# A change to a kernel

A Trainium2 kernel in raw Bass. Each change is traced through the code before it is run; then its result is given, and at the end why.

## The inputs

From the reference program:

~~~python
kernel_name = 'mk_gnn_preln_d1_gnn_r8_3d1fe4'
_drawn_inputs = setup_inputs
def setup_inputs(seed: int=0):
    np.random.seed(seed)
    _w = jnp.asarray
    def _rec_inputs():
        import jax
        import jax.numpy as jnp
        _gk = jax.random.key(seed)
        x = -0.0002117 + 1 * jax.random.normal(jax.random.fold_in(_gk, 1), (12500, 256), jnp.float32)
        src = jax.random.randint(jax.random.fold_in(_gk, 2), (200000,), 0, 12500, jnp.int32)
        dst = jax.random.randint(jax.random.fold_in(_gk, 3), (200000,), 0, 12500, jnp.int32)
        _o = jnp.argsort(dst, stable=True)
        src = src[_o]
        dst = dst[_o]
        return (x, src, dst)
    x, src, dst = _rec_inputs()
    def _L0_gnn_setup():
        import jax, jax.numpy as jnp
        import numpy as np
        N = 12500
        D = 256
        E = 37500
        BN_EPS = 1e-05
        def _batchnorm(x, gamma, beta):
            mean = jnp.mean(x, axis=0)
            var = jnp.var(x, axis=0)
            return (x - mean) * jax.lax.rsqrt(var + BN_EPS) * gamma + beta
        key = jax.random.key(seed)
        ks = jax.random.split(key, 8)
        h = jax.random.normal(ks[0], (N, D), dtype=jnp.float32)
        edge_index = jax.random.randint(ks[1], (2, E), 0, N, dtype=jnp.int64)
        W1 = jax.random.normal(ks[2], (D, 2 * D), dtype=jnp.float32) / np.sqrt(D)
        b1 = jnp.zeros((2 * D,), dtype=jnp.float32)
        g1 = jnp.ones((2 * D,), dtype=jnp.float32)
        bt1 = jnp.zeros((2 * D,), dtype=jnp.float32)
        W2 = jax.random.normal(ks[3], (2 * D, D), dtype=jnp.float32) / np.sqrt(2 * D)
        b2 = jnp.zeros((D,), dtype=jnp.float32)
        g2 = jnp.ones((D,), dtype=jnp.float32)
        bt2 = jnp.zeros((D,), dtype=jnp.float32)
        eps_gin = jnp.zeros((), dtype=jnp.float32)
        return {'h': h, 'edge_index': edge_index, 'W1': W1, 'b1': b1, 'g1': g1, 'bt1': bt1, 'W2': W2, 'b2': b2, 'g2': g2, 'bt2': bt2, 'eps_gin': eps_gin}
    _L0_gnn_all = _L0_gnn_setup()
    _L0_gnn_in = {k: v for k, v in _L0_gnn_all.items() if k in ('W1', 'b1', 'g1', 'bt1', 'W2', 'b2', 'g2', 'bt2', 'eps_gin')}
    del _L0_gnn_all
    return {'x': x, 'src': src, 'dst': dst, 'L0_gnn_W1': _L0_gnn_in['W1'], 'L0_gnn_b1': _L0_gnn_in['b1'], 'L0_gnn_g1': _L0_gnn_in['g1'], 'L0_gnn_bt1': _L0_gnn_in['bt1'], 'L0_gnn_W2': _L0_gnn_in['W2'], 'L0_gnn_b2': _L0_gnn_in['b2'], 'L0_gnn_g2': _L0_gnn_in['g2'], 'L0_gnn_bt2': _L0_gnn_in['bt2'], 'L0_gnn_eps_gin': _L0_gnn_in['eps_gin']}
def setup_inputs(seed=0):
    import zlib
    import numpy as np
    out = dict(_drawn_inputs(seed))
    spreads = {'L0_gnn_b1': (0.0, 0.8),
     'L0_gnn_g1': (1.0, 0.2),
     'L0_gnn_bt1': (0.0, 0.302),
     'L0_gnn_b2': (0.0, 0.8),
     'L0_gnn_g2': (1.0, 0.2),
     'L0_gnn_bt2': (0.0, 0.1)}
    factors = {}
    for name, (base, spread) in spreads.items():
        noise = np.random.default_rng([zlib.crc32(name.encode()), seed]).standard_normal(out[name].shape)
        drawn = base * np.exp(spread * noise) if base else spread * noise
        out[name] = jnp.asarray(drawn.astype(out[name].dtype))
    for name, factor in factors.items():
        out[name] = (out[name] * factor).astype(out[name].dtype)
    return out
~~~

## The kernel

This version passes the check below. Parts that the changes do not touch are left out, as marked.

~~~python
import concourse.bass as bass
from concourse import mybir
from contextlib import ExitStack
P = 128
D = 256
F = 512
# ... lines 7 to 12 stand in the diff
LN_EPS = BN_EPS = 1e-5
BANK = 512
Q = 4
QN = Q * P
XU = 8
XW = Q * D
X_FIRST = 7
X_EARLY = 16
def ceil(a, b):
    return -(-a // b)
def build(nc, x, src, dst, W1, b1, g1, bt1, W2, b2, g2, bt2, eps_gin, out):
    f32, i32 = mybir.dt.float32, mybir.dt.int32
    ALU = mybir.AluOpType
    ACT = mybir.ActivationFunctionType
    X = mybir.AxisListType.X
    N, E = x.shape[0], src.shape[0]
    NI = ceil(E, P * SLOTS)
# ... lines 30 to 38 stand in the diff
    REDGE = E % P
    NZ = NT * P + W
    GW = max(w for w in range(1, BANK + 1) if N % w == 0)
    NW = N // GW
# ... lines 43 to 70 stand in the diff
        tab_i = [work[:, n * EB * P:(n + 1) * EB * P].bitcast(i32).rearrange("p (b e) -> p b e", e=P) for n in (0, 1)]
        tab_f = [work[:, (2 + n) * EB * P:(3 + n) * EB * P].rearrange("p (b e) -> p b e", e=P) for n in (0, 1)]
        piece = [once[:, sum(ONCE[:n]):sum(ONCE[:n + 1])] for n in range(len(ONCE))]
        g_row, g_h = work[:, 0:D], work[:, D:2 * D]
        g_sel = work[:, 2 * D:2 * D + GW]
        g_iota = work[:, 1024:1024 + GW]
        g_dst = work[:, 1600:1601]
        g_stat, g_mv, g_nb = work[:, 1610:1616], work[:, 1620:1622], work[:, 1624:1625]
        g_idx = work[:, 1632:1633].bitcast(i32)
# ... lines 80 to 86 stand in the diff
        early_ = piece[0]
        first_i = early_[0:SLOTS, 0:P].bitcast(i32)
        first_f = early_[0:SLOTS, P:2 * P]
        row0 = early_[:, 2 * P:3 * P]
        base_f = early_[:, 384:384 + NG]
        sched = early_[:, 384 + NG:384 + 2 * NG].bitcast(i32)
        iota_w = sb("iota_w", [P, W])
        ident = sb("ident", [P, P])
        prm = early_[0:18, 384 + 2 * NG:384 + 2 * NG + P]
        prmT = sb("prmT", [P, 18])
        b1T, g1T, bt1T = prmT[:, 0:4], prmT[:, 4:8], prmT[:, 8:12]
        b2T, g2T, bt2T = prmT[:, 12:14], prmT[:, 14:16], prmT[:, 16:18]
        eps1 = sb("eps1", [P, 1])
# ... lines 100 to 102 left out
        st = sb("st", [P, 2, GT, 6])
        mv = sb("mv", [P, 2, GT, 2])
        nb = sb("nb", [P, 2, GT])
        xt = piece[5]
        xst = sb("xst", [P, 6])
# ... lines 108 to 119 stand in the diff
        mv1 = sb("mv1", [P, FB, 2])
        sc1 = sb("sc1", [P, FB])
        sh1 = sb("sh1", [P, FB])
        tmp1 = sb("tmp1", [P, FB])
        mv2 = sb("mv2", [P, DB, 2])
        sc2 = sb("sc2", [P, DB])
# ... lines 126 to 134 stand in the diff
        flag_ps = ps[0:1, 5, 0:P]
        g_ps = ps[:, 6:8, :]
        c_ps = [[ps[:, 2 * b + f, :] for f in range(DB)] for b in (0, 1)]
        o_ps = [ps[:, 4 + 2 * b:6 + 2 * b, :] for b in (0, 1)]
        s_ident, s_iota, s_pad, s_zero, s_w = (sem(n) for n in ("s_ident", "s_iota", "s_pad", "s_zero", "s_w"))
        s_apart = sem("s_apart")
        s_first, s_firstf, s_firstT = sem("s_first"), sem("s_firstf"), sem("s_firstT")
        s_tab = [sem("s_tab_src"), sem("s_tab_dst")]
        s_prm, s_par = sem("s_prm"), sem("s_par")
        s_tabf, s_tr, s_trc = ([sem(f"{a}_{b}") for b in ("src", "dst")] for a in ("s_tabf", "s_tr", "s_trc"))
        s_base, s_pre, s_flagT, s_flag = sem("s_base"), sem("s_pre"), sem("s_flagT"), sem("s_flag")
        s_gd, s_gi, s_gr, s_gs, s_gh, s_gm, s_gp, s_gv, s_gq, s_gend = (
            sem(n) for n in ("s_gd", "s_gi", "s_gr", "s_gs", "s_gh", "s_gm", "s_gp", "s_gv", "s_gq", "s_gend"))
        s_idx = sem("s_idx")
# ... lines 149 to 154 stand in the diff
        s_bn1, s_bn2, s_root1, s_root2 = sem("s_bn1"), sem("s_bn2"), sem("s_root1"), sem("s_root2")
        s_tin = [sem(f"s_tin{b}") for b in range(2)]
        s_u, s_c, s_y, s_yst = sem("s_u"), sem("s_c"), sem("s_y"), sem("s_yst")
        s_x = [sem(f"s_x{b}") for b in range(XU)]
        s_o = sem("s_o")
        s_rl, s_oT, s_sum = sem("s_rl"), sem("s_oT"), sem("s_sum")
# ... lines 161 to 170 left out
        def at_least(i, least):
            return not isinstance(i, int) or i >= least
# ... lines 173 to 178 left out
        def chunks(eng, un, n_full, body, tail):
            rounds = n_full // un
            def round_(r):
                for k in range(un):
                    body(r * un + k, k, r)
            if rounds:
                over(eng, 1, rounds, round_)
            for q in range(rounds * un, n_full):
                body(q, q % un, q // un)
            if TAILN:
                tail(n_full, n_full % un, n_full // un)
# ... lines 190 to 195 left out
        def _(sp):
            sp.dma_start(first_i, src[0:SLOTS * P].rearrange("(t e) -> t e", e=P)).then_inc(s_first, 16)
# ... lines 198 to 201 left out
            sp.wait_ge(s_pad, 2)
            for n, a in ((1, dst), (0, src)):
                at = FULLB * P * P
# ... lines 205 to 212 left out
            for a in (b1, g1, bt1, b2, g2, bt2):
                k = a.shape[0] // P
                sp.dma_start(prm[r:r + k, :], a.rearrange("(r c) -> r c", c=P)).then_inc(s_prm, 16)
                r += k
            sp.dma_start(eps1[:, :], eps_gin.partition_broadcast(P)).then_inc(s_prm, 16)
            sp.dma_start(W1s[:, :, :], W1.rearrange("(k p) n -> p k n", p=P)).then_inc(s_w, 16)
            sp.dma_start(W2s[:, :, :], W2.rearrange("(k p) n -> p k n", p=P)).then_inc(s_w, 16)
            def load_node_tile(c, n=P):
# ... lines 221 to 234 stand in the diff
                    sp.wait_ge(s_x[k], 16 * r)
                sp.dma_start(x_place(q, rows_),
# ... lines 237 to 262 stand in the diff
                    load_t(q, k, r)
# ... lines 264 to 270 stand in the diff
                            (at_tin, s_u, FB * (last[0] + 1)),
                            (at_u + 2, s_c, last[1] + 1),
                            (at_u, s_c, last[0] + 1)):
                for q in range(m, min(m + 2, NQF)):
                    sp.wait_ge(s, v)
                    load_x(q)
            if TAILN:
                sp.wait_ge(s_rl, DB)
                load_x(NQF, TAILN // 4)
        @block.gpsimd
        def _(pool):
            nc.gpsimd.memset(tab_i[0][:, EB - 1, :], 0).then_inc(s_pad, 1)
            nc.gpsimd.memset(tab_i[1][:, EB - 1, :], N).then_inc(s_pad, 1)
            nc.gpsimd.memset(ident[:, :], 0.0).then_inc(s_ident, 1)
# ... lines 285 to 291 stand in the diff
            nc.gpsimd.memset(aggT[:, :, 0:ZP], 0.0).then_inc(s_zero, 1)
            def gather(i):
                for j in range(GI):
                    g = i * GI + j
                    tiles = tiles_of(i, j)
                    if not tiles:
                        continue
                    if at_least(i, 1):
                        pool.wait_ge(s_h, g - GI + 1)
                    wait_apart(pool, s_idx, g + 1)
                    for k in range(tiles):
                        s = j * GT + k
                        nc.gpsimd.indirect_dma_start(
                            out=rows[:, s, :], out_offset=None, in_=x[:, :],
                            in_offset=bass.IndirectOffsetOnAxis(ap=idx[:, s:s + 1], axis=0)).then_inc(s_rows[j], 16)
# ... lines 307 to 328 left out
        def _(dve):
            V = nc.vector
            def partial_moments(rows_of, stats, s_stats):
                for r, o in zip(rows_of, stats):
                    last = V.bn_stats(o, r)
                last.then_inc(s_stats, 1)
            def moments(stats, mean_var, s_stats, s_mean, v):
                wait_apart(dve, s_stats, v)
                for o, m in zip(stats, mean_var):
                    last = V.bn_aggr(m, o)
# ... lines 339 to 345 left out
            def own(instruction):
                done[0] += 1
                instruction.then_inc(s_par, 1)
                dve.wait_ge(s_par, done[0])
# ... lines 350 to 358 left out
            V.tensor_copy(idx[:, :], misc_ps[:, 0:SLOTS]).then_inc(s_idx, GI)
# ... lines 360 to 365 left out
            for b in range(NTR):
                w = min(4, EB - 4 * b) * P
                dve.wait_ge(s_tr[1], b + 1)
                V.tensor_copy(dst_f[:, 4 * b * P:4 * b * P + w], tr_ps[1][b % 2][:, 0:w]).then_inc(s_trc[1], 1)
# ... lines 370 to 373 left out
            def mean_and_var(i, j):
                g, r = i * GI + j, j % 2
                if at_least(g, 2):
                    dve.wait_ge(s_h, g - 1)
                moments([st[:, r, k, :] for k in range(GT)], [mv[:, r, k, :] for k in range(GT)], s_bn, s_mv, g + 1)
            def scale(i, j):
                r = j % 2
# ... lines 381 to 386 stand in the diff
            def next_rows(i, j):
                V.tensor_copy(idx[:, j * GT:(j + 1) * GT],
                              src_i[:, bass.ds((i + 1) * SLOTS + j * GT, GT)]).then_inc(s_idx, 1)
            statistics(0, 0)
            mean_and_var(0, 0)
# ... lines 392 to 399 stand in the diff
            own(V.tensor_scalar(iota_w[:, :], iota_w[:, :], -HALF, None, ALU.add))
            selection(0, 0)
            statistics(0, 1)
            mean_and_var(0, 1)
            own(V.tensor_tensor(base_f, base_f, sched, ALU.subtract))
# ... lines 405 to 408 left out
            mean_and_var(0, 2)
            own(V.tensor_reduce(chk[:, 0:1], rel, X, ALU.max, apply_absolute_value=True))
            own(V.tensor_reduce(chk[:, 1:2], base_f, X, ALU.min))
            own(V.tensor_scalar(chk[:, 2:3], chk[:, 0:1], -1.0, 2 * HALF, ALU.mult, ALU.add))
# ... lines 413 to 419 stand in the diff
            dve.wait_ge(s_flagT, 2)
            own(V.tensor_reduce(flag_f[:, :], flag_ps, X, ALU.min))
            V.tensor_scalar(flag[:, :], flag_f[:, :], HALF, None, ALU.is_ge).then_inc(s_flag, 1)
            V.tensor_copy(prmT[:, :], prm_ps).then_inc(s_par, 1)
            V.tensor_scalar(eps1[:, :], eps1[:, :], 1.0, None, ALU.add).then_inc(s_par, 1)
            dve.wait_ge(s_par, done[0] + 2)
# ... lines 426 to 432 stand in the diff
            dve.wait_ge(s_zero, 6)
            dve.wait_ge(s_pre, 2)
            with dve.If(ok < 1):
                dve.wait_ge(s_iota, 3)
                V.memset(g_nb, 0.0).then_inc(s_gd, 1)
                with dve.Fori(0, TILES) as t:
                    own = t * (4 + 2 * NW) + 1
                    dve.wait_ge(s_gd, own)
                    V.tensor_copy(g_idx, src_i[:, bass.ds(t, 1)]).then_inc(s_gi, 1)
                    V.tensor_copy(g_dst, dst_f[:, bass.ds(t, 1)]).then_inc(s_gd, 1)
                    dve.wait_ge(s_gr, 16 * t + 16)
                    V.bn_stats(g_stat, g_row).then_inc(s_gd, 1)
                    wait_apart(dve, s_gd, own + 2)
# ... lines 446 to 448 left out
                    dve.wait_ge(s_gd, own + 3)
                    V.scalar_tensor_tensor(g_nb, g_mv[:, 0:1], -1.0, g_mv[:, 1:2], ALU.mult, ALU.mult).then_inc(s_gs, 1)
                    dve.wait_ge(s_gh, t + 1)
                    V.memset(g_nb, 0.0).then_inc(s_gd, 1)
                    with dve.Fori(0, NW) as w:
                        n = t * NW + w
                        dve.wait_ge(s_gd, own + 4 + 2 * w)
                        V.tensor_tensor(g_sel, g_iota, g_dst.to_broadcast([P, GW]), ALU.is_equal).then_inc(s_gm, 1)
                        dve.wait_ge(s_gm, n + 1)
                        V.tensor_scalar(g_dst, g_dst, float(-GW), None, ALU.add).then_inc(s_gd, 1)
                        dve.wait_ge(s_gp, n + 1)
                        z = aggT[:, :, bass.ds(w * GW, GW)]
                        V.tensor_tensor(z, z, g_ps[:, :, 0:GW], ALU.add).then_inc(s_gd, 1)
# ... lines 462 to 474 stand in the diff
            def mean_and_var_node_tile(c, n=P):
# ... lines 476 to 533 stand in the diff
                    last = V.bn_aggr(mean_var[:, f, :], stats_[:, f, :])
                last.then_inc(s_own, 1)
                dve.wait_ge(s_root, 1)
                V.reciprocal(tmp[:, :], tmp[:, :]).then_inc(s_own, 1)
                dve.wait_ge(s_own, 2)
                V.tensor_tensor(scale[:, :], tmp[:, :], gT, ALU.mult).then_inc(s_own, 1)
                dve.wait_ge(s_own, 3)
# ... lines 541 to 547 stand in the diff
                    y = aggT[:, f, bass.ds(q * QN, n)]
                    last = V.scalar_tensor_tensor(y, c_ps[k % 2][f][:, 0:n], b2T[:, f:f + 1], y, ALU.add, ALU.add)
                last.then_inc(s_y, 1)
                dve.wait_ge(s_y, q + 1)
                for f in range(DB):
                    last = V.bn_stats(st2[:, f, bass.ds(q * 6, 6)], aggT[:, f, bass.ds(q * QN, n)])
                last.then_inc(s_yst, 1)
            chunks(dve, 4, NQF, y_chunk, lambda q, k, r: y_chunk(q, k, r, TAILN))
            batch_norm(st2, mv2, g2T, bt2T, sc2, sh2, tmp2, DB, s_bn2, s_root2, s_yst, NQ)
            def residual(q, k, r, rows_=P):
                dve.wait_ge(s_x[k], 16 * r + 16)
                dve.wait_ge(s_oT, q + 1)
                V.tensor_tensor(x_place(q, rows_), o_ps[k % 2][0:rows_, :, :],
                                x_place(q, rows_), ALU.add).then_inc(s_sum, 1)
            chunks(dve, XU, NQF, residual, lambda q, k, r: residual(q, k, r, TAILN // 4))
        @block.scalar
        def _(act):
            S = nc.scalar
            act.preload_act_table(ACT.Sqrt)
            def zero_step(n):
                S.memzero(aggT[:, :, ZA[n]:ZA[n + 1]]).then_inc(s_zero, 1)
# ... lines 569 to 572 left out
            for b in range(NTR):
                w = min(4, EB - 4 * b) * P
                act.wait_ge(s_tr[0], b + 1)
                S.copy(src_i[:, 4 * b * P:4 * b * P + w], tr_ps[0][b % 2][:, 0:w]).then_inc(s_trc[0], 1)
            def root(i, j):
                act.wait_ge(s_mv, i * GI + j + 1)
                var = mv[:, j % 2, :, 1]
                S.activation(var, var, ACT.Sqrt, bias=LN_EPS).then_inc(s_sd, 1)
            def root_node_tile(c, n=P):
                act.wait_ge(s_xmv, c + 1)
                S.activation(xmv[0:n, 1:2], xmv[0:n, 1:2], ACT.Sqrt, bias=LN_EPS).then_inc(s_xsd, 1)
            def normalise(i, j):
                g, r = i * GI + j, j % 2
                act.wait_ge(s_st, g + 1)
                if at_least(g, 2):
                    act.wait_ge(s_agg, g - 1)
                for k in range(GT):
                    last = S.activation(hrow[:, r, k, :], rows[:, j * GT + k, :], ACT.Relu,
                                        bias=nb[:, r, k:k + 1], scale=mv[:, r, k, 1:2])
                last.then_inc(s_h, 1)
            def norm_node_tile(c, n=P):
                act.wait_ge(s_xst, c + 1)
# ... lines 595 to 612 stand in the diff
                    zero_step(2)
                normalise(0, j)
            act.wait_ge(s_flag, 1)
            ok = act.value_load(flag[0:1, 0:1], min_val=0, max_val=1)
            with act.If(ok < 1):
                with act.Fori(0, TILES) as t:
                    act.wait_ge(s_gv, t + 1)
                    S.activation(g_mv[:, 1:2], g_mv[:, 1:2], ACT.Sqrt, bias=LN_EPS).then_inc(s_gq, 1)
                    act.wait_ge(s_gs, t + 1)
                    S.activation(g_h, g_row, ACT.Relu, bias=g_nb, scale=g_mv[:, 1:2]).then_inc(s_gh, 1)
# ... lines 623 to 667 stand in the diff
                if at_least(q, 2):
                    act.wait_ge(s_oT, q - 1)
                for f in range(DB):
                    S.activation(rl[k % 2][:, f, 0:n], aggT[:, f, bass.ds(q * QN, n)], ACT.Relu,
                                 bias=sh2[:, f:f + 1], scale=sc2[:, f:f + 1]).then_inc(s_rl, 1)
            chunks(act, XU, NQF, relu2, lambda q, k, r: relu2(q, k, r, TAILN))
        @block.tensor
        def _(pe):
            T = nc.tensor
            pe.wait_ge(s_ident, 2)
            pe.wait_ge(s_firstf, 1)
            T.transpose(misc_ps[:, 0:SLOTS], first_f, ident[0:SLOTS, 0:SLOTS]).then_inc(s_firstT, 1)
            def table(n, banks):
                pe.wait_ge(s_tabf[n], 1)
                for b in banks:
                    if b >= 2:
                        pe.wait_ge(s_trc[n], b - 1)
                    for m in range(min(4, EB - 4 * b)):
                        last = T.transpose(tr_ps[n][b % 2][:, m * P:(m + 1) * P], tab_f[n][:, 4 * b + m, :],
                                           ident[:, :])
                    last.then_inc(s_tr[n], 1)
            table(1, range(NTR))
# ... lines 690 to 723 stand in the diff
            pe.wait_ge(s_prm, 16 * 7)
            T.transpose(prm_ps, prm[:, :], ident[0:18, 0:18]).then_inc(s_flagT, 1)
            pe.wait_ge(s_pre, 1)
            T.transpose(flag_ps, chk[:, 3:4], ident[:, :]).then_inc(s_flagT, 1)
            pe.wait_ge(s_flag, 1)
            ok = pe.value_load(flag[0:1, 0:1], min_val=0, max_val=1)
            with pe.If(ok < 1):
                with pe.Fori(0, TILES) as t:
                    wait_apart(pe, s_gh, t + 1)
                    with pe.Fori(0, NW) as w:
                        pe.wait_ge(s_gm, t * NW + w + 1)
                        for f in range(DB):
                            last = T.matmul(g_ps[:, f, 0:GW], g_h[:, f * P:(f + 1) * P], g_sel, start=True, stop=True)
# ... lines 737 to 771 stand in the diff
                for m in range(DB):
                    for f in range(FB):
                        if m == 0:
                            pe.wait_ge(s_u, FB * q + f + 1)
                        last = T.matmul(c_ps[k % 2][m][:, 0:n], W2s[:, f, m * P:(m + 1) * P], u[:, k % 2, f, 0:n],
# ... lines 777 to 783 stand in the diff
                for f in range(DB):
                    pe.wait_ge(s_rl, DB * q + f + 1)
                    for m in range(4):
                        at = (m % 2) * D + f * P
                        last = T.transpose(o_ps[k % 2][0:n // 4, m // 2, at:at + P],
                                           rl[k % 2][:, f, m:n:4], ident[:, :])
                last.then_inc(s_oT, 1)
# ... lines 791 to 809 left out
~~~

## The check

Each version is built for the chip and then run in the instruction-level simulator with its race detector on. The run must end, and the outputs must be finite and agree with the reference within bounds. A version can fail by a data race, a semaphore race, a deadlock, NaN or inf, wrong values, a read of memory that it has not written, or a refusal by the build. The simulator fills memory that was never written with NaN and refuses most reads of bytes that still belong to an earlier tile.

## Change 1, to the kernel above

~~~diff
--- before.py
+++ after.py
@@ -7,6 +7,8 @@
 DB, FB = D // P, F // P
 GT = 4
 GI = 4
+PG = 2
+WT = GT * GI // PG
 SLOTS = GT * GI
 W = 96
 HALF = (W - 1) / 2
@@ -30,9 +32,10 @@
     NT = ceil(N, P)
     assert NI == NT and NI >= 4 and N % 4 == 0 and NI * GI <= BANK
     LASTN = N - P * (NT - 1)
-    NG, NE = NI * GI, NI * SLOTS
+    NG, NE = NI * PG, NI * SLOTS
     TILES = ceil(E, P)
-    GROUPS = ceil(TILES, GT)
+    HALVES = ceil(TILES, GT)
+    assert ceil(TILES, WT) == NG and SLOTS - (NE - TILES) > WT
     EB = ceil(NE, P)
     FULLB = E // (P * P)
     RROWS = E // P - FULLB * P
@@ -43,28 +46,29 @@
     LAG = 2
     NQF, NQ = N // QN, ceil(N, QN)
     TAILN = N - NQF * QN
+    assert LAG == 2 and NT % Q == 2 and TAILN == P + LASTN
     ctx = ExitStack()
     with ctx:
         def sb(name, shape, dt=f32):
             return ctx.enter_context(nc.sbuf_tensor(name, shape, dt))
         def sem(name):
             return ctx.enter_context(nc.semaphore(name))
-        t_dram = nc.dram_tensor("t_T", (NT, P, FB * P), f32, kind="Internal").ap()
+        t_dram = nc.dram_tensor("t_T", (NQ, P, FB, QN), f32, kind="Internal").ap()
         aggT = sb("aggT", [P, DB, NZ])
-        n_st1, n_w1, n_sel, n_tb, n_zt = max(FB * NT * 6, 512 + 2 * NG), DB * F, 2 * GT * W, FB * P, DB * P
-        ONCE = [n_st1, n_w1, n_sel, n_tb, n_zt, D, D]
-        MAIN = [8192, sum(ONCE), 2 * EB * P + NE, (SLOTS + 2 * GT) * D]
+        n_early, n_w1, n_sel = max(FB * NQ * 6, 384 + 2 * NG + P), DB * F, 2 * GT * W
+        n_tb, n_zt = FB * QN, DB * QN
+        ONCE = [n_early, n_w1, n_sel, n_tb, n_zt, D, D, 2 * D]
+        MAIN = [X_FIRST * XW, sum(ONCE), 2 * EB * P + NE, (SLOTS + 2 * GT) * D]
         U_AT = X_EARLY * XW
         TIN_AT = U_AT + 2 * FB * QN
-        ST2_AT = TIN_AT + 2 * Q * FB * P
+        ST2_AT = TIN_AT + 2 * FB * QN
         assert TIN_AT >= sum(MAIN[:2])
         assert NQF * XW <= ST2_AT
         arena = sb("arena", [P, max(sum(MAIN), ST2_AT + DB * NQ * 6)])
         work, once, tables, ring = (arena[:, sum(MAIN[:n]):sum(MAIN[:n + 1])] for n in range(4))
-        LAST_AT = X_FIRST * XW
-        assert LAST_AT >= 4 * EB * P and LAST_AT + DB * P + FB * P <= 8192
+        assert MAIN[0] >= 4 * EB * P and (DB + FB) * TAILN <= EB * P
         u = arena[:, U_AT:TIN_AT].rearrange("p (b f n) -> p b f n", b=2, n=QN)
-        tin = arena[:, TIN_AT:ST2_AT].rearrange("p (b c f n) -> p b c f n", b=2, c=Q, n=P)
+        tin = arena[:, TIN_AT:ST2_AT].rearrange("p (b f n) -> p b f n", b=2, n=QN)
         st2 = arena[:, ST2_AT:ST2_AT + DB * NQ * 6].rearrange("p (f s) -> p f s", f=DB)
         rows = ring[:, 0:SLOTS * D].rearrange("p (s d) -> p s d", d=D)
         hrow = ring[:, SLOTS * D:].rearrange("p (b s d) -> p b s d", b=2, d=D)
@@ -80,7 +84,7 @@
         src_i = tables[:, 0:EB * P].bitcast(i32)
         dst_f = tables[:, EB * P:2 * EB * P]
         rel = tables[:, 2 * EB * P:2 * EB * P + NE]
-        rel_g = rel.rearrange("p (g k) -> p g k", k=GT)
+        rel_g = rel.rearrange("p (g k) -> p g k", k=WT)
         idx = sb("idx", [P, SLOTS], i32)
         base_i = sb("base_i", [1, NG], i32)
         sel = piece[2].rearrange("p (b k w) -> p b k w", b=2, w=W)
@@ -108,12 +112,14 @@
         xmv = sb("xmv", [P, 2])
         xnb = sb("xnb", [P, 1])
         hx = piece[6]
-        zt = [a.rearrange("p (f n) -> p f n", n=P) for a in (piece[4], work[:, LAST_AT:LAST_AT + n_zt])]
-        tb = [a.rearrange("p (f n) -> p f n", n=P) for a in
-              (piece[3], work[:, LAST_AT + n_zt:LAST_AT + n_zt + n_tb])]
+        zt = piece[4].rearrange("p (f n) -> p f n", n=QN)
+        tb = piece[3].rearrange("p (f n) -> p f n", n=QN)
+        zt_last = tables[:, 0:DB * TAILN].rearrange("p (f n) -> p f n", n=TAILN)
+        tb_last = tables[:, DB * TAILN:(DB + FB) * TAILN].rearrange("p (f n) -> p f n", n=TAILN)
+        win_sb = [piece[7][0:W, b * D:(b + 1) * D] for b in (0, 1)]
         W1s = piece[1].rearrange("p (k n) -> p k n", n=F)
         W2s = sb("W2s", [P, FB, D])
-        st1 = piece[0][:, 0:FB * NT * 6].rearrange("p (f s) -> p f s", f=FB)
+        st1 = piece[0][:, 0:FB * NQ * 6].rearrange("p (f s) -> p f s", f=FB)
         x_tail = aggT[:, :, 0:QN]
         rl = [W2s.rearrange("p f d -> p (f d)").rearrange("p (f n) -> p f n", n=QN),
               sb("rl_odd", [P, DB, QN])]
@@ -126,9 +132,10 @@
         sh2 = sb("sh2", [P, DB])
         tmp2 = sb("tmp2", [P, DB])
         ps = ctx.enter_context(nc.psum_tensor("ps", [P, 8, BANK], f32))
-        agg_ps = [ps[:, b, 0:DB * W].rearrange("p (f w) -> p f w", w=W) for b in (0, 1)]
-        hT_ps = [ps[:, b, 0:D].rearrange("p (f n) -> p f n", n=P) for b in (2, 5, 6)]
-        t_ps = [ps[:, b, :].rearrange("p (f n) -> p f n", n=P) for b in (3, 4)]
+        win_ps = [ps[0:W, b, 0:D] for b in (0, 1)]
+        winT_ps = ps[:, 2, 0:DB * W].rearrange("p (f w) -> p f w", w=W)
+        hT_ps, hT_last = (ps[:, b, 0:D].rearrange("p (f n) -> p f n", n=P) for b in (3, 0))
+        t_ps = [ps[:, 4 + m, :] for m in range(FB)]
         tr_ps = [[ps[:, 2 + b, :] for b in (0, 1)], [ps[:, 4 + b, :] for b in (0, 1)]]
         misc_ps = ps[:, 6, :]
         prm_ps = ps[:, 7, 0:18]
@@ -149,6 +156,7 @@
         s_rows = [sem(f"s_rows{j}") for j in range(GI)]
         s_bn, s_mv, s_sd, s_rstd, s_st, s_h, s_sel, s_agg, s_add = (
             sem(n) for n in ("s_bn", "s_mv", "s_sd", "s_rstd", "s_st", "s_h", "s_sel", "s_agg", "s_add"))
+        s_ev, s_wT = sem("s_ev"), sem("s_wT")
         s_xt, s_xbn, s_xmv, s_xsd, s_xrs, s_xst, s_hx, s_hT, s_hTc, s_zt, s_t, s_tb, s_tst, s_td = (
             sem(n) for n in ("s_xt", "s_xbn", "s_xmv", "s_xsd", "s_xrs", "s_xst", "s_hx", "s_hT", "s_hTc", "s_zt",
                              "s_t", "s_tb", "s_tst", "s_td"))
@@ -221,14 +229,12 @@
                 if at_least(c, 1):
                     sp.wait_ge(s_hx, c)
                 sp.dma_start(xt[0:n, :], x[bass.ds(c * P, n), :]).then_inc(s_xt, 16)
-            def store_tT(c, b=0):
-                sp.wait_ge(s_tb, c + 1)
-                sp.dma_start(t_dram[bass.ds(c, 1), :, :].rearrange("c p f -> (c p) f"),
-                             tb[b].rearrange("p f n -> p (f n)")).then_inc(s_td, 16)
-            def node_tiles(c):
-                load_node_tile(c + 1)
-                if at_least(c, 1):
-                    store_tT(c - 1)
+            def store_t(q):
+                sp.wait_ge(s_tb, FB * (q + 1))
+                if q < NQF:
+                    sp.dma_start(t_dram[q, :, :, :], tb[:, :, :]).then_inc(s_td, 16)
+                else:
+                    sp.dma_start(t_dram[q, :, :, 0:TAILN], tb_last[:, :, :]).then_inc(s_td, 16)
             def load_x(q, rows_=P):
                 k, r = q % XU, q // XU
                 if r:
@@ -237,26 +243,27 @@
                              x[q * QN:q * QN + rows_ * 4, :].rearrange("(p b k) d -> p b (k d)", b=2, k=2)
                              ).then_inc(s_x[k], 16)
             load_node_tile(0)
-            for c in range(NT - 2):
-                node_tiles(c)
+            for c in range(1, NT - 1):
+                load_node_tile(c)
+                if c >= Q + LAG and c % Q == LAG:
+                    store_t((c - Q - LAG) // Q)
             load_node_tile(NT - 1, LASTN)
             for q in range(min(X_FIRST, NQF)):
                 load_x(q)
-            store_tT(NT - 3)
-            def load_t(q, k, r, tiles=Q):
+            def load_t(q, k, r, n=QN):
                 if at_least(q, 2):
                     sp.wait_ge(s_u, FB * (q - 1))
-                sp.dma_start(tin[:, k % 2, 0:tiles, :, :].rearrange("p c f n -> p c (f n)"),
-                             t_dram[bass.ds(q * Q, tiles), :, :].rearrange("c p f -> p c f")
+                sp.dma_start(tin[:, k % 2, :, 0:n],
+                             t_dram[bass.ds(q, 1), :, :, 0:n].rearrange("c p f n -> p (c f) n")
                              ).then_inc(s_tin[k % 2], 16)
-            sp.wait_ge(s_agg, GROUPS)
-            sp.wait_ge(s_td, 16 * (NT - 2))
+            sp.wait_ge(s_agg, HALVES)
+            sp.wait_ge(s_td, 16 * (NQF - 1))
             ahead = min(2, NQF - 1)
             for q in range(ahead):
                 load_t(q, q, 0)
-            store_tT(NT - 2)
-            store_tT(NT - 1, 1)
-            sp.wait_ge(s_td, 16 * NT)
+            store_t(NQF - 1)
+            store_t(NQF)
+            sp.wait_ge(s_td, 16 * NQ)
             sp.wait_ge(s_bn1, 5)
             def load_both(q, k, r):
                 if at_least(q, ahead):
@@ -264,7 +271,7 @@
                 if isinstance(q, int):
                     for m in range(X_FIRST + 2 * q, min(X_FIRST + 2 * q + 2, X_EARLY, NQF)):
                         load_x(m)
-            chunks(sp, 8, NQF, load_both, lambda q, k, r: load_t(q, k, r, ceil(TAILN, P)))
+            chunks(sp, 8, NQF, load_both, lambda q, k, r: load_t(q, k, r, TAILN))
             last = [NQ - 1 - (NQ - 1 - b) % 2 for b in (0, 1)]
             at_u, at_tin = U_AT // XW, TIN_AT // XW
             for m, s, v in ((at_tin + 2, s_u, FB * (last[1] + 1)),
@@ -285,7 +292,7 @@
             pool.wait_ge(s_ident, 1)
             nc.gpsimd.affine_select(out=ident[:, :], in_=ident[:, :], compare_op=ALU.not_equal, fill=1.0, base=0,
                                     pattern=[[-1, P]], channel_multiplier=1).then_inc(s_ident, 1)
-            nc.gpsimd.iota(sched, pattern=[[P, NI], [0, GI]], base=P * (1 - LAG),
+            nc.gpsimd.iota(sched, pattern=[[P, NI], [0, PG]], base=P * (1 - LAG),
                            channel_multiplier=0).then_inc(s_iota, 1)
             nc.gpsimd.iota(iota_w[:, :], pattern=[[1, W]], base=0, channel_multiplier=0,
                            allow_small_or_imprecise_dtypes=True).then_inc(s_iota, 1)
@@ -381,6 +388,8 @@
                 scale_and_shift(mv[:, r, :, 0], mv[:, r, :, 1], nb[:, r, :], s_sd, s_rstd, s_st, i * GI + j + 1)
             def selection(i, j):
                 g = i * GI + j
+                if g >= 2:
+                    dve.wait_ge(s_agg, g - 1)
                 V.tensor_tensor(sel[:, j % 2, :, :],
                                 rel[:, bass.ds(g * GT, GT)].unsqueeze(2).to_broadcast([P, GT, W]),
                                 iota_w[:, :].unsqueeze(1).to_broadcast([P, GT, W]), ALU.is_equal).then_inc(s_sel, 1)
@@ -392,8 +401,8 @@
             dve.wait_ge(s_base, 1)
             own(V.tensor_scalar(base_f, misc_ps[:, 0:NG], HALF, None, ALU.add))
             dve.wait_ge(s_iota, 2)
-            own(V.tensor_tensor(rel_g, dst_f[:, 0:NE].rearrange("p (g k) -> p g k", k=GT),
-                                base_f.unsqueeze(2).to_broadcast([P, NG, GT]), ALU.subtract))
+            own(V.tensor_tensor(rel_g, dst_f[:, 0:NE].rearrange("p (g k) -> p g k", k=WT),
+                                base_f.unsqueeze(2).to_broadcast([P, NG, WT]), ALU.subtract))
             scale(0, 0)
             dve.wait_ge(s_trc[0], NTR)
             next_rows(0, 0)
@@ -413,7 +422,6 @@
             V.tensor_reduce(chk[:, 3:4], chk[:, 1:3], X, ALU.min).then_inc(s_pre, 1)
             scale(0, 2)
             next_rows(0, 2)
-            dve.wait_ge(s_agg, 1)
             selection(0, 2)
             statistics(0, 3)
             mean_and_var(0, 3)
@@ -426,7 +434,6 @@
             scale(0, 3)
             next_rows(0, 3)
             V.tensor_copy(base_i[:, :], misc_ps[0:1, 0:NG]).then_inc(s_pre, 1)
-            dve.wait_ge(s_agg, 2)
             selection(0, 3)
             dve.wait_ge(s_flag, 1)
             ok = dve.value_load(flag[0:1, 0:1], min_val=0, max_val=1)
@@ -462,13 +469,13 @@
                 V.memset(base_i[:, :], NT * P).then_inc(s_gend, 1)
                 dve.wait_ge(s_gend, 1)
                 dve.wait_ge(s_gd, TILES * (4 + 2 * NW) + 1)
-            def add_window(g, r):
-                at = dve.value_load(base_i[0:1, bass.ds(g, 1)], min_val=0, max_val=NT * P)
-                dve.wait_ge(s_agg, g + 1)
-                if at_least(g, 1):
-                    dve.wait_ge(s_add, g)
+            def add_window(w):
+                at = dve.value_load(base_i[0:1, w:w + 1], min_val=0, max_val=NT * P)
+                dve.wait_ge(s_wT, w + 1)
+                if w >= 1:
+                    dve.wait_ge(s_add, w)
                 z = aggT[:, :, bass.ds(at, W)]
-                V.tensor_tensor(z, z, agg_ps[r], ALU.add).then_inc(s_add, 1)
+                V.tensor_tensor(z, z, winT_ps, ALU.add).then_inc(s_add, 1)
             def statistics_node_tile(c, n=P):
                 dve.wait_ge(s_xt, 16 * c + 16)
                 partial_moments([xt[0:n, :]], [xst[0:n, :]], s_xbn)
@@ -476,58 +483,59 @@
                 moments([xst[0:n, :]], [xmv[0:n, :]], s_xbn, s_xmv, c + 1)
             def scale_node_tile(c, n=P):
                 scale_and_shift(xmv[0:n, 0:1], xmv[0:n, 1:2], xnb[0:n, :], s_xsd, s_xrs, s_xst, c + 1)
-            def z_tile(c, added, n=P, b=0, hb=0):
+            def z_tile(c, added, n=P):
                 dve.wait_ge(s_hT, c + 1)
                 dve.wait_ge(s_add, added)
-                if at_least(c, 1) and b == 0:
-                    dve.wait_ge(s_t, c)
-                V.scalar_tensor_tensor(zt[b][:, :, 0:n], hT_ps[hb][:, :, 0:n], eps1[:, 0:1],
-                                       aggT[:, :, bass.ds(c * P, n)], ALU.mult, ALU.add).then_inc(s_zt, 1)
-            def t_stats(c, n=P, b=0):
-                dve.wait_ge(s_tb, c + 1)
-                for f in range(FB):
-                    last = V.bn_stats(st1[:, f, bass.ds(c * 6, 6)], tb[b][:, f, 0:n])
-                last.then_inc(s_tst, 1)
+                if c % Q == 0 and Q <= c < NQF * Q:
+                    dve.wait_ge(s_t, FB * (c // Q))
+                at = (c % Q) * P
+                z, hT = zt if c < NQF * Q else zt_last, hT_ps if c < NT - 1 else hT_last
+                V.scalar_tensor_tensor(z[:, :, at:at + n], hT[:, :, 0:n], eps1[:, 0:1],
+                                       aggT[:, :, c * P:c * P + n], ALU.mult, ALU.add).then_inc(s_zt, 1)
+            def t_stats(q, m):
+                dve.wait_ge(s_tb, FB * q + m + 1)
+                t = tb if q < NQF else tb_last
+                V.bn_stats(st1[:, m, q * 6:q * 6 + 6], t[:, m, :]).then_inc(s_tst, 1)
             def iteration(i):
                 a, c = i - LAG + 1, i - LAG
+                q = (i - LAG) // Q - 1
                 for j in range(GI):
                     if not tiles_of(i, j):
                         continue
                     statistics(i, j)
-                    if at_least(a, 0) and j == 0:
+                    if j == 0:
                         statistics_node_tile(a)
-                    add_window(i * GI + j - 2, j % 2)
                     mean_and_var(i, j)
-                    if at_least(a, 0) and j == 0:
+                    if j == 0:
                         mean_and_var_node_tile(a)
                     selection(i, j)
-                    if not isinstance(i, int) or i < NI - 1:
+                    if i < NI - 1:
                         next_rows(i, j)
-                    if at_least(c, 1) and j == 1:
-                        t_stats(c - 1)
                     scale(i, j)
-                    if at_least(a, 0) and j == 0:
+                    if j == 0:
                         scale_node_tile(a)
-                    if at_least(c, 0) and j == 1:
-                        z_tile(c, i * GI)
-            add_window(0, 0)
-            add_window(1, 1)
-            iteration(1)
-            iteration(2)
-            for i in range(LAG + 1, NI - 1):
+                    if j == 1:
+                        add_window(PG * i - 1)
+                        if c >= 0:
+                            z_tile(c, PG * i)
+                    if j == 3:
+                        add_window(PG * i)
+                    if q >= 0 and c % Q == 0:
+                        for m in ((0,), (1, 2), (3,), ())[j]:
+                            t_stats(q, m)
+            add_window(0)
+            for i in range(1, NI):
                 iteration(i)
-            iteration(NI - 1)
             statistics_node_tile(NT - 1, LASTN)
             mean_and_var_node_tile(NT - 1, LASTN)
-            V.memset(tb[1], 0.0)
-            add_window(GROUPS - 2, GROUPS % 2)
+            add_window(NG - 2)
             scale_node_tile(NT - 1, LASTN)
-            add_window(GROUPS - 1, (GROUPS - 1) % 2)
-            z_tile(NT - 2, GROUPS, P, 0, 1)
-            t_stats(NT - 3)
-            z_tile(NT - 1, GROUPS, LASTN, 1, 2)
-            t_stats(NT - 2)
-            t_stats(NT - 1, LASTN, 1)
+            add_window(NG - 1)
+            z_tile(NT - 2, NG)
+            z_tile(NT - 1, NG, LASTN)
+            for q in (NQF - 1, NQF):
+                for m in range(FB):
+                    t_stats(q, m)
             def batch_norm(stats_, mean_var, gT, btT, scale, shift, tmp, blocks, s_own, s_root, s_stats, v):
                 dve.wait_ge(s_stats, v)
                 for f in range(blocks):
@@ -541,7 +549,7 @@
                 V.tensor_tensor(tmp[:, :], mean_var[:, :, 0], scale[:, :], ALU.mult).then_inc(s_own, 1)
                 dve.wait_ge(s_own, 4)
                 V.tensor_tensor(shift[:, :], btT, tmp[:, :], ALU.subtract).then_inc(s_own, 1)
-            batch_norm(st1, mv1, g1T, bt1T, sc1, sh1, tmp1, FB, s_bn1, s_root1, s_tst, NT)
+            batch_norm(st1, mv1, g1T, bt1T, sc1, sh1, tmp1, FB, s_bn1, s_root1, s_tst, FB * NQ)
             def y_chunk(q, k, r, n=QN):
                 dve.wait_ge(s_c, q + 1)
                 for f in range(DB):
@@ -595,18 +603,24 @@
                 if at_least(c, 1):
                     act.wait_ge(s_hT, c)
                 S.activation(hx[0:n, :], xt[0:n, :], ACT.Relu, bias=xnb[0:n, :], scale=xmv[0:n, 1:2]).then_inc(s_hx, 1)
-            def keep_hT(c, n=P, hb=0):
+            def keep_hT(c, n=P):
                 act.wait_ge(s_zt, c + 1)
-                S.copy(aggT[:, :, bass.ds(c * P, n)], hT_ps[hb][:, :, 0:n]).then_inc(s_hTc, 1)
-            def t_and_b1(c, n=P, b=0):
-                act.wait_ge(s_t, c + 1)
-                if at_least(c, 1) and b == 0:
-                    act.wait_ge(s_td, 16 * c)
-                    act.wait_ge(s_tst, c)
-                for f in range(FB):
-                    last = S.activation(tb[b][:, f, 0:n], t_ps[b][:, f, 0:n], ACT.Identity, bias=b1T[:, f:f + 1],
-                                        scale=1.0)
-                last.then_inc(s_tb, 1)
+                hT = hT_ps if c < NT - 1 else hT_last
+                S.copy(aggT[:, :, c * P:c * P + n], hT[:, :, 0:n]).then_inc(s_hTc, 1)
+            def keep_window(w):
+                act.wait_ge(s_agg, min(GI // PG * (w + 1), HALVES))
+                if w >= 2:
+                    act.wait_ge(s_wT, w - 1)
+                S.copy(win_sb[w % 2], win_ps[w % 2]).then_inc(s_ev, 1)
+            def t_and_b1(q, m):
+                act.wait_ge(s_t, FB * q + m + 1)
+                if 1 <= q < NQF:
+                    if m == 0:
+                        act.wait_ge(s_td, 16 * q)
+                    act.wait_ge(s_tst, FB * (q - 1) + m + 1)
+                t, n = (tb, QN) if q < NQF else (tb_last, TAILN)
+                S.activation(t[:, m, :], t_ps[m][:, 0:n], ACT.Identity, bias=b1T[:, m:m + 1], scale=1.0
+                             ).then_inc(s_tb, 1)
             for j in range(GI):
                 root(0, j)
                 if j == 2:
@@ -623,45 +637,52 @@
                 act.wait_ge(s_gend, 1)
             def iteration(i):
                 a, c = i - LAG + 1, i - LAG
+                q = (i - LAG) // Q - 1
                 for j in range(GI):
                     if not tiles_of(i, j):
                         continue
                     root(i, j)
-                    if at_least(a, 0) and j == 0:
+                    if j == 0:
                         root_node_tile(a)
                     normalise(i, j)
-                    if at_least(a, 0) and j == 0:
+                    if j == 0:
                         norm_node_tile(a)
-                    if at_least(c, 0) and j == 2:
-                        keep_hT(c)
-                if isinstance(i, int) and i == NI - 1:
-                    root_node_tile(NT - 1, LASTN)
-                    norm_node_tile(NT - 1, LASTN)
-                if at_least(c, 0):
-                    t_and_b1(c)
-            iteration(1)
-            iteration(2)
-            for i in range(LAG + 1, NI - 1):
+                        keep_window(PG * i - 1)
+                    if q >= 0 and c % Q == 0:
+                        for m in ((1, 2), (3,), (), ())[j]:
+                            t_and_b1(q, m)
+                    if j == 2:
+                        if c >= 0:
+                            keep_hT(c)
+                        keep_window(PG * i)
+                    if j == 3 and c >= 0 and c % Q == Q - 1:
+                        t_and_b1(c // Q, 0)
+            keep_window(0)
+            for i in range(1, NI):
                 iteration(i)
-            iteration(NI - 1)
-            keep_hT(NT - 2, P, 1)
-            keep_hT(NT - 1, LASTN, 2)
-            t_and_b1(NT - 2)
-            t_and_b1(NT - 1, LASTN, 1)
+            keep_window(NG - 1)
+            root_node_tile(NT - 1, LASTN)
+            norm_node_tile(NT - 1, LASTN)
+            t_and_b1(NQF - 1, 0)
+            keep_hT(NT - 2)
+            keep_hT(NT - 1, LASTN)
+            for m in range(1, FB):
+                t_and_b1(NQF - 1, m)
+            for m in range(FB):
+                t_and_b1(NQF, m)
             def batch_root(mean_var, tmp, s_own, s_root):
                 act.wait_ge(s_own, 1)
                 S.activation(tmp[:, :], mean_var[:, :, 1], ACT.Sqrt, bias=BN_EPS).then_inc(s_root, 1)
             batch_root(mv1, tmp1, s_bn1, s_root1)
             act.wait_ge(s_bn1, 5)
-            def relu1(q, k, r, tiles=Q):
+            def relu1(q, k, r, n=QN):
                 act.wait_ge(s_tin[k % 2], 32 * r + 16 * (k // 2) + 16)
                 if at_least(q, 2):
                     act.wait_ge(s_c, q - 1)
                 for f in range(FB):
-                    S.activation(u[:, k % 2, f, 0:tiles * P].rearrange("p (c n) -> p c n", n=P),
-                                 tin[:, k % 2, 0:tiles, f, :], ACT.Relu, bias=sh1[:, f:f + 1],
+                    S.activation(u[:, k % 2, f, 0:n], tin[:, k % 2, f, 0:n], ACT.Relu, bias=sh1[:, f:f + 1],
                                  scale=sc1[:, f:f + 1]).then_inc(s_u, 1)
-            chunks(act, 4, NQF, relu1, lambda q, k, r: relu1(q, k, r, ceil(TAILN, P)))
+            chunks(act, 4, NQF, relu1, lambda q, k, r: relu1(q, k, r, TAILN))
             batch_root(mv2, tmp2, s_bn2, s_root2)
             act.wait_ge(s_bn2, 5)
             def relu2(q, k, r, n=QN):
@@ -690,34 +711,43 @@
             table(0, range(1))
             pe.wait_ge(s_trc[1], NTR)
             pe.wait_ge(s_par, 2)
-            T.matmul(misc_ps[:, 0:NG], row0, dst_f[:, 0:NE:GT], start=True, stop=True).then_inc(s_base, 1)
+            T.matmul(misc_ps[:, 0:NG], row0, dst_f[:, 0:NE:WT], start=True, stop=True).then_inc(s_base, 1)
             table(0, range(1, NTR))
             def aggregate(i, j):
-                g, r = i * GI + j, j % 2
+                g, w, r = i * GI + j, i * PG + j // 2, j % 2
+                if r == 0 and w >= 2:
+                    pe.wait_ge(s_ev, w - 1)
+                pe.wait_ge(s_sel, g + 1)
                 pe.wait_ge(s_h, g + 1)
-                pe.wait_ge(s_sel, g + 1)
-                if at_least(g, 2):
-                    pe.wait_ge(s_add, g - 1)
+                ends = r == 1 or g == HALVES - 1
+                for k in range(GT):
+                    last = T.matmul(win_ps[w % 2], sel[:, r, k, :], hrow[:, r, k, :],
+                                    start=r == 0 and k == 0, stop=ends and k == GT - 1)
+                last.then_inc(s_agg, 1)
+            def transpose_window(w):
+                pe.wait_ge(s_ev, w + 1)
+                if w >= 1:
+                    pe.wait_ge(s_add, w)
                 for f in range(DB):
-                    for k in range(GT):
-                        last = T.matmul(agg_ps[r][:, f, :], hrow[:, r, k, f * P:(f + 1) * P], sel[:, r, k, :],
-                                        start=k == 0, stop=k == GT - 1)
-                last.then_inc(s_agg, 1)
-            def transpose_h(c, n=P, hb=0):
+                    last = T.transpose(winT_ps[:, f, :], win_sb[w % 2][:, f * P:(f + 1) * P], ident[0:W, 0:W])
+                last.then_inc(s_wT, 1)
+            def transpose_h(c, n=P):
                 pe.wait_ge(s_hx, c + 1)
-                if at_least(c, 1) and hb == 0:
+                if 1 <= c < NT - 1:
                     pe.wait_ge(s_hTc, c)
+                hT = hT_ps if c < NT - 1 else hT_last
                 for f in range(DB):
-                    last = T.transpose(hT_ps[hb][:, f, 0:n], hx[0:n, f * P:(f + 1) * P], ident[0:n, 0:n])
+                    last = T.transpose(hT[:, f, 0:n], hx[0:n, f * P:(f + 1) * P], ident[0:n, 0:n])
                 last.then_inc(s_hT, 1)
-            def times_W1(c, n=P, b=0):
-                pe.wait_ge(s_zt, c + 1)
-                if at_least(c, 1) and b == 0:
-                    pe.wait_ge(s_tb, c)
-                for m in range(FB):
-                    for k in range(DB):
-                        last = T.matmul(t_ps[b][:, m, 0:n], W1s[:, k, m * P:(m + 1) * P], zt[b][:, k, 0:n],
-                                        start=k == 0, stop=k == DB - 1)
+            def times_W1(q, m):
+                if m == 0:
+                    pe.wait_ge(s_zt, min(Q * (q + 1), NT))
+                if q >= 1:
+                    pe.wait_ge(s_tb, FB * (q - 1) + m + 1)
+                z, n = (zt, QN) if q < NQF else (zt_last, TAILN)
+                for k in range(DB):
+                    last = T.matmul(t_ps[m][:, 0:n], W1s[:, k, m * P:(m + 1) * P], z[:, k, :],
+                                    start=k == 0, stop=k == DB - 1)
                 last.then_inc(s_t, 1)
             aggregate(0, 0)
             aggregate(0, 1)
@@ -737,35 +767,40 @@
                         last.then_inc(s_gp, 1)
                 pe.wait_ge(s_gend, 1)
             def iteration(i):
-                a, c = i - LAG + 1, i - LAG
+                c = i - LAG
                 for j in range(GI):
                     if not tiles_of(i, j):
                         continue
-                    last = isinstance(i, int) and i == NI - 1
-                    if at_least(c, 0) and j == 0:
+                    if c >= 0 and j == 0:
                         transpose_h(c)
-                    if last and j == 1:
-                        times_W1(c)
                     aggregate(i, j)
-                    if last and j == 1:
-                        transpose_h(NT - 2, P, 1)
-                    if at_least(c, 0) and j == 1 and not last:
-                        times_W1(c)
+                    if j == 0:
+                        transpose_window(PG * i - 1)
+                        if c >= Q and c % Q == 0:
+                            times_W1(c // Q - 1, 3)
+                    if j == 2:
+                        transpose_window(PG * i)
+                    if c >= 0 and c % Q == Q - 1 and i < NI - 1:
+                        for m in ((), (), (0,), (1, 2))[j]:
+                            times_W1(c // Q, m)
             pe.wait_ge(s_w, 32)
             aggregate(0, 2)
+            transpose_window(0)
             aggregate(0, 3)
-            iteration(1)
-            iteration(2)
-            for i in range(LAG + 1, NI - 1):
+            for i in range(1, NI):
                 iteration(i)
-            iteration(NI - 1)
-            transpose_h(NT - 1, LASTN, 2)
-            times_W1(NT - 2)
-            times_W1(NT - 1, LASTN, 1)
-            def keep_warm(n):
+            transpose_h(NT - 2)
+            times_W1(NQF - 1, 0)
+            transpose_window(NG - 1)
+            transpose_h(NT - 1, LASTN)
+            for m in range(1, FB):
+                times_W1(NQF - 1, m)
+            for m in range(FB):
+                times_W1(NQF, m)
+            def keep_warm(n, bank):
                 for _ in range(n):
-                    T.matmul(ps[:, 7, 0:P], ident[:, :], ident[:, :], start=True, stop=True)
-            keep_warm(26)
+                    T.matmul(ps[:, bank, 0:P], ident[:, :], ident[:, :], start=True, stop=True)
+            keep_warm(26, 1)
             def times_W2(q, k, r, n=QN):
                 if at_least(q, 2):
                     pe.wait_ge(s_y, q - 1)
@@ -777,7 +812,7 @@
                                         start=f == 0, stop=f == FB - 1)
                 last.then_inc(s_c, 1)
             chunks(pe, 4, NQF, times_W2, lambda q, k, r: times_W2(q, k, r, TAILN))
-            keep_warm(16)
+            keep_warm(16, 7)
             def transpose_out(q, k, r, n=QN):
                 if at_least(q, 2):
                     pe.wait_ge(s_sum, q - 1)
~~~

### Trace

1. The hunks in order.
   - Constants: `PG = 2`, `WT = 8`. `NG = NI * PG`, and `HALVES` replaces `GROUPS`.
   - Arena: `t_dram` becomes (NQ,P,FB,QN). `n_early`, `n_tb`, `n_zt`, an eighth piece and `MAIN[0]` change. `tin` is re-viewed.
   - Views: `rel_g` by 8; single `zt` and `tb` of 512 columns; `zt_last` and `tb_last` in `tables`; `win_sb` in piece 7; smaller `st1`.
   - PSUM: `win_ps` banks 0,1; `winT_ps` 2; `hT_ps` 3; `hT_last` 0; `t_ps` 4–7.
   - Semaphores: `s_ev` and `s_wT` are new; `s_t`, `s_tb`, `s_tst` count FB per chunk.
   - SP: `store_t`, `load_t`. Pool: `sched` pattern. DVE: `selection` wait, `add_window`, `z_tile`, `t_stats`, tail. ACT: `keep_window`, `t_and_b1`, `relu1`. PE: swapped aggregate, `transpose_window`, `times_W1`, `keep_warm` bank.

2. Numbers. E=200000 and N=12500 give NI=NT=98, LASTN=84, TILES=1563, HALVES=391, NG=196, NE=1568, EB=13, NQF=24, NQ=25, TAILN=212. The asserts hold: ceil(1563/8)=196; 16-5=11>8; 98%4=2; 212=128+84; 6656≤7168; 6·212=1272≤1664.

3. Space. `n_early`=max(600,904)=904, which the early views fill exactly (`prm` is 776:904). The pieces sum to 6792, and `MAIN` is 7168, 6792, 4896, 6144 = 25000 floats. The old arena was 24576+300=24876. Growth is 496 bytes, while `base_i` falls from 392 to 196 words (784 bytes). The total shrinks. `NQF * XW`=24576=`ST2_AT`, and `TIN_AT`=20480≥13960.

4. Does a window of 8 tiles fit W=96? 1024 sorted edges at 16 per node span about 64 nodes, with a spread of a few. `rel` therefore stays within 47.5. The base of iteration i is near 128i against `sched`=128(i-1), and the cumulative wander is a few tens of nodes at most. The padded dst N=12500 falls in the last window at columns below NZ=12640, and column 12500 lies outside the last node tile (12416..12499). The fast path is taken and the values are right.

5. Aggregate orientation. `T.matmul(win_ps[w % 2], sel[:, r, k, :], hrow[:, r, k, :]` has a 128x96 stationary and a 128x256 moving operand, so the output is 96x256 in one bank. Start occurs only at `r == 0 and k == 0`, with eight matmuls per window and no other group in that bank. At w=195 only g=390 exists: `ends` is true there and start is at its k=0. The Trainium skill's PSUM page says a first matmul clears bits over its whole bank and quadrants; banks 0 and 1 each hold one open group, so nothing is lost. The two transposes in bank 2 do not accumulate. The transpose input [96,128] with `ident[0:W, 0:W]` gives [128,96], as `winT_ps` needs.

6. Bank 0/1 reuse: `if r == 0 and w >= 2: pe.wait_ge(s_ev, w - 1)` waits for the copy of w-2. ACT reads after `s_agg` reaches 2(w+1), capped at 391. For w=194 the count is 390, which is g 0..389; for w=195 it is 391. `win_sb[w % 2]` is rewritten after `s_wT`≥w-1, the transpose of w-2. Bank 2 is rewritten after `s_add`≥w, the add of w-1. Closed.

7. Older tenants of the banks. Bank 2 held `tr_ps[0]`, read by ACT; `keep_window(0)` follows on ACT and precedes `transpose_window(0)` via `s_ev`. Bank 3 is first rewritten after `s_hx`≥1. Banks 4–7 (`tr_ps[1]`, flag, misc, prm) are first rewritten after `s_zt`≥4, later on DVE than all their reads. `hT_last` in bank 0 comes after PE waited `s_ev`≥196, which covers w=194. `keep_warm(26, 1)` comes after the same wait. `times_W2` is gated by `s_u`, later on ACT than `keep_hT(NT - 1)`.

8. Is the sel guard lost with the old DVE order? Buffer r was last read by aggregate g-2, and `selection` now has `dve.wait_ge(s_agg, g - 1)` itself. `normalise` keeps the same wait for `hrow`.

9. Deadlock, start. PE runs aggregate(0,2), then waits `s_ev`≥1. ACT reaches `keep_window(0)` after normalise(0,3), needing `s_agg`≥2 and DVE's scale(0,3), all before or at the flag. DVE's selection(0,3) needs `s_agg`≥2. No cycle.

10. Deadlock, iteration i=6 (c=4, q=0).
   - PE j0: `transpose_h(4)` needs `s_hx` 5 (i=5) and `s_hTc` 4 (i=5). Aggregate needs `s_ev` 11. Then `transpose_window(11)` needs `s_ev` 12 from ACT j0 and `s_add` 11 from DVE i=5 j3. Then `times_W1(0,3)`.
   - ACT j0: norm of tile 5 needs `s_hT` 5, the first PE item. `keep_window(11)` needs `s_agg` 24, the previous iteration. `t_and_b1(0,1)` and (0,2) need `s_t` 2 and 3 from PE i=5 j3. At j1, m=3 needs PE j0.
   - DVE j1: `add_window(11)` needs `s_wT` 12; `z_tile(4)` needs `s_t` 4; both from PE j0. `t_stats` m=1,2 need ACT j0, and m=3 at j2 needs ACT j1.
   - Every wait looks backwards. `s_zt`≥4 for `times_W1(0,0)` at PE i=5 j2 comes from DVE i=5 j1.

11. `tb` reuse. `store_t(q)` follows load 4q+6 on SP and needs `s_tb` 4(q+1), reached at i=4q+6 j1; load 4q+7 is wanted only at i=4q+8. ACT rewrites plane m after `s_td`≥16q (taken at m=0) and `s_tst`≥4(q-1)+m+1. Only store q-1 can be in flight at that wait, so the count cannot be filled by a later DMA. The DMA page warns about shared semaphores in flight: stores 23 and 24 may overlap, but the next wait is the full 16·25.

12. Tail. In i=97, j=3 is skipped, so `add_window(194)` and `t_and_b1(23,0)` must appear afterwards. They do.
   - PE: transpose_h(96), W1(23,0), window 195 (`s_ev` 196, `s_add` 195), transpose_h(97) (`s_hx` 98), the rest.
   - ACT: keep_window(195), root and norm of 97, t_and_b1(23,0) with `s_td` 368 (store 22), keep_hT(96), keep_hT(97), then the remaining planes.
   - DVE: add 194, scale 97, add 195, z 96, z 97, statistics.
   - Scale 97 needs the ACT root, which needs only `s_xmv` 98 and `keep_window(195)`. No cycle. `s_tst` ends at 100=FB*NQ.

13. Does `zt_last`/`tb_last` overwrite live `src_i`? The last reader is `next_rows` at i=96. `z_tile(96)` waits `s_add` 196, reached through transposes, aggregate, normalise, gathers and `s_idx`. ACT writes `tb_last` after `s_t`, later still. Columns 0:128 and 128:212 are both written before `z[:, k, :]` reads 212. `load_x` reaches those bytes only after `s_bn1`≥5 and `s_td`=400.

14. Adds against `keep_hT`: windows of iteration i start at or above 128(i-1), while `keep_hT(i-2)` writes below that. Earlier windows are ordered by `s_add`, then `s_zt`. `z_tile(c, PG * i)` thus has every contribution.

15. DRAM layout: the store writes [P,FB,QN] or its 212 columns, and `load_t` and `relu1` take the same columns, so the unwritten tail is never read. `"c p f n -> p (c f) n"` merges a size-1 `c`; the address is sound, though whether the builder merges a non-adjacent unit dim is not shown. `tin` loads wait `s_agg`≥391, after all `rows` and `hrow` reads.

16. Other names: `GROUPS`, `LAST_AT` and `n_st1` do not appear in the printed result; `tiles_of` and some lines are left out. `bn_stats` on 512 columns occurs already in `y_chunk`.

17. No fault was found. The riskiest new access is the single `tb` rewritten per chunk against its store and statistics; `act.wait_ge(s_td, 16 * q)` with the `s_tst` wait closes it. The remaining doubt is the rearrange of a unit dimension. The forecast is a pass.

Verdict before the run: it passes the check (chance of passing: 86 in 100).

### Result

The version passed the check. It also gave the right result on a Trainium2 chip.

## Why change 1 passed

A near version failed with a data race:

~~~text
PsumBankConflict: PSUM bank conflict (core 0): DVE READ(ps) and the earlier PE WRITE(ps) both use PSUM bank 1, partitions 0-31, and nothing orders them: the earlier instruction is PE instruction #2618 and engine DVE is only synchronized with PE instructions through #2608.
Prior Instruction I-28301 :  PE Matmult out=[dt.float32@ps_set+512:[[4096, 128], [1, 128]]] in=[dt.float32@ident_set:[[128, 128], [1, 128]], dt.float32@ident_set:[[128, 128], [1, 128]]] start_tensor_calc=True stop_tensor_calc=True tile_size=(128, 128) tile_position=(0, 0) 
[cut]
~~~

From that version to this one:

~~~diff
--- before.py
+++ after.py
@@ -798,8 +798,8 @@
             for m in range(FB):
                 times_W1(NQF, m)
-            def keep_warm(n):
+            def keep_warm(n, bank):
                 for _ in range(n):
-                    T.matmul(ps[:, 1, 0:P], ident[:, :], ident[:, :], start=True, stop=True)
-            keep_warm(26)
+                    T.matmul(ps[:, bank, 0:P], ident[:, :], ident[:, :], start=True, stop=True)
+            keep_warm(26, 1)
             def times_W2(q, k, r, n=QN):
                 if at_least(q, 2):
@@ -813,5 +813,5 @@
                 last.then_inc(s_c, 1)
             chunks(pe, 4, NQF, times_W2, lambda q, k, r: times_W2(q, k, r, TAILN))
-            keep_warm(16)
+            keep_warm(16, 7)
             def transpose_out(q, k, r, n=QN):
                 if at_least(q, 2):
~~~

The easiest break is the bank that the warm-up matmuls write. `c_ps` takes `ps[:, 2 * b + f, :]`, banks 0 to 3, so the last `times_W2` chunk, q=24 with k=0, leaves its result in banks 0 and 1. DVE reads them in `y_chunk` once `s_c` reaches 25, while PE goes straight on to the second `keep_warm` without a wait. `keep_warm(16, 7)` sends that burst to bank 7.

Bank 7's last earlier reader is ACT's `t_and_b1(24, 3)`, which precedes relu1's `s_u` increments that PE waited for. Its next use, `o_ps[1]`, is written by PE and read only after `s_oT`.

The near version wrote `ps[:, 1, 0:P]` in both bursts. The message names bank 1 (`ps_set+512`), two `ident` operands, and a DVE synchronized with PE only through #2608 while the write is #2618. The reader is likely the last `y_chunk`.

The first burst may stay in bank 1: its last reader is `keep_window(195)`, covered by `pe.wait_ge(s_ev, w + 1)` at w=195, and the next bank 1 writes come from PE. The Trainium skill's PSUM page gives the rule: two engines on one bank and quadrant at once collide, whatever the columns.

The trace in hindsight. The forecast was right. The pass rests on steps 6 to 14, but the near version's risk was not closed. Step 7 clears `keep_warm(26, 1)` and `times_W2`; the second burst, `keep_warm(16, 7)`, is examined nowhere. Step 5's "eight matmuls per window" is false for w=195: only g=390 exists, so four. The other numbers recount correctly: 25000 floats, `s_tst` 100, `s_td` 368 and 400. The result settles step 15's doubt: the build accepts `"c p f n -> p (c f) n"`. Step 4's claim that the fast path is taken rested partly on an estimate of the window spread.

To carry over. When a change reassigns PSUM banks, check each call of a helper that writes a scratch bank separately: find which engine may still be reading that bank at that call, and which PE wait already covers that read.
